# A change to a kernel

A Trainium2 kernel in Tile for eight cores. Each change is traced through the code before it is run; then its result is given, and at the end why.

## The reference

~~~python
import numpy as np
import jax
import jax.numpy as jnp
def _softmax(x, axis=-1):
    return jax.nn.softmax(x, axis=axis)
def _gelu(x):
    return jax.nn.gelu(x, approximate=True)
def _silu(x):
    return jax.nn.silu(x)
def _sigmoid(x):
    return jax.nn.sigmoid(x)
def _layernorm(x, axis=-1, eps=1e-05):
    m = jnp.mean(x, axis=axis, keepdims=True)
    v = jnp.var(x, axis=axis, keepdims=True)
    return (x - m) / jnp.sqrt(v + eps)
def _scatter_add(tgt, idx, src, axis=0):
    return tgt.at[idx].add(src)
def _segment_sum(src, seg, n):
    return jax.ops.segment_sum(src, seg, n)
kernel_name = 'mk_macaron_d1_jaxref_r2_fcdcc5'
def setup_float32(seed: int=0):
    np.random.seed(seed)
    _w = jnp.asarray
    def _L0_attn_setup():
        import jax, jax.numpy as jnp
        import numpy as np
        import math
        B, T, D, H = (2, 1024, 512, 16)
        DH = D // H
        def _rope_tensor(t, dh):
            pos = jnp.arange(t, dtype=jnp.float32)
            angles = pos[:, None] / 10000.0 ** (jnp.arange(0, dh, 2, dtype=jnp.float32) / dh)
            rope = jnp.stack([jnp.cos(angles), jnp.sin(angles)], axis=-1).reshape(t, dh)
            return rope
        def _rotate(x):
            return jnp.stack([-x[..., 1::2], x[..., 0::2]], axis=-1).reshape(x.shape)
        key = jax.random.key(0)
        k1, k2, k3 = jax.random.split(key, 3)
        x = jax.random.normal(k1, (B, T, D), dtype=jnp.float32)
        Wqkv = jax.random.normal(k2, (3 * D, D), dtype=jnp.float32) * 0.02
        bqkv = jnp.zeros((3 * D,), dtype=jnp.float32)
        Wproj = jax.random.normal(k3, (D, D), dtype=jnp.float32) * 0.02
        bproj = jnp.zeros((D,), dtype=jnp.float32)
        return {'x': x, 'Wqkv': Wqkv, 'bqkv': bqkv, 'Wproj': Wproj, 'bproj': bproj}
    _L0_attn_in = _L0_attn_setup()
    def _L0_ffn_setup():
        import jax, jax.numpy as jnp
        import numpy as np
        D_MODEL = 512
        M = 64
        INNER = 16
        key = jax.random.key(0)
        ks = jax.random.split(key, 9)
        def init(k, shape, fan_in):
            bound = 1.0 / np.sqrt(fan_in)
            return jax.random.uniform(k, shape, jnp.float32, -bound, bound)
        x = jax.random.normal(ks[0], (16, 2048, D_MODEL), dtype=jnp.float32)
        Win = init(ks[1], (D_MODEL, M), D_MODEL)
        bin_ = init(ks[2], (M,), D_MODEL)
        W1 = init(ks[3], (M, INNER), 1)
        b1 = init(ks[4], (M, INNER), 1)
        W2 = init(ks[5], (M, INNER), INNER)
        b2 = init(ks[6], (M,), INNER)
        Wout = init(ks[7], (M, D_MODEL), M)
        bout = init(ks[8], (D_MODEL,), M)
        return {'x': x, 'Win': Win, 'bin_': bin_, 'W1': W1, 'b1': b1, 'W2': W2, 'b2': b2, 'Wout': Wout, 'bout': bout}
    _L0_ffn_in = _L0_ffn_setup()
    _d = {'L0_attn_x': _L0_attn_in['x'], 'L0_attn_Wqkv': _L0_attn_in['Wqkv'], 'L0_attn_bqkv': _L0_attn_in['bqkv'], 'L0_attn_Wproj': _L0_attn_in['Wproj'], 'L0_attn_bproj': _L0_attn_in['bproj'], 'L0_ffn_Win': _L0_ffn_in['Win'], 'L0_ffn_bin_': _L0_ffn_in['bin_'], 'L0_ffn_W1': _L0_ffn_in['W1'], 'L0_ffn_b1': _L0_ffn_in['b1'], 'L0_ffn_W2': _L0_ffn_in['W2'], 'L0_ffn_b2': _L0_ffn_in['b2'], 'L0_ffn_Wout': _L0_ffn_in['Wout'], 'L0_ffn_bout': _L0_ffn_in['bout']}
    _x0 = _d['L0_attn_x']
    _d['L0_attn_x'] = jax.random.normal(jax.random.fold_in(jax.random.key(0), 1), (4, 2048, 512), dtype=_x0.dtype)
    del _x0
    return _d
def reference_float32(L0_attn_x, L0_attn_Wqkv, L0_attn_bqkv, L0_attn_Wproj, L0_attn_bproj, L0_ffn_Win, L0_ffn_bin_, L0_ffn_W1, L0_ffn_b1, L0_ffn_W2, L0_ffn_b2, L0_ffn_Wout, L0_ffn_bout):
    def _L0_attn_ref(x, Wqkv, bqkv, Wproj, bproj):
        import jax, jax.numpy as jnp
        import numpy as np
        import math
        B, T, D, H = (2, 1024, 512, 16)
        DH = D // H
        def _rope_tensor(t, dh):
            pos = jnp.arange(t, dtype=jnp.float32)
            angles = pos[:, None] / 10000.0 ** (jnp.arange(0, dh, 2, dtype=jnp.float32) / dh)
            rope = jnp.stack([jnp.cos(angles), jnp.sin(angles)], axis=-1).reshape(t, dh)
            return rope
        def _rotate(x):
            return jnp.stack([-x[..., 1::2], x[..., 0::2]], axis=-1).reshape(x.shape)
        b, t, d = x.shape
        qkv = x @ Wqkv.T + bqkv
        qkv = qkv.reshape(b, t, H, 3 * DH).transpose(0, 2, 1, 3)
        q, k, v = jnp.split(qkv, 3, axis=-1)
        rope = _rope_tensor(t, DH)
        q = q * rope + _rotate(q) * (1.0 - rope)
        k = k * rope + _rotate(k) * (1.0 - rope)
        att = jnp.einsum('bhtd,bhsd->bhts', q, k) * (1.0 / math.sqrt(DH))
        causal = jnp.tril(jnp.ones((t, t), dtype=bool))
        att = jnp.where(causal, att, -jnp.inf)
        att = jax.nn.softmax(att, axis=-1)
        y = jnp.einsum('bhts,bhsd->bhtd', att, v)
        y = y.transpose(0, 2, 1, 3).reshape(b, t, d)
        return y @ Wproj.T + bproj
    def _L0_ffn_ref(x, Win, bin_, W1, b1, W2, b2, Wout, bout):
        import jax, jax.numpy as jnp
        import numpy as np
        D_MODEL = 512
        M = 64
        INNER = 16
        s = jnp.einsum('btd,dm->btm', x, Win) + bin_
        h = jax.nn.relu(s[..., None] * W1 + b1)
        g = jnp.einsum('btmh,mh->btm', h, W2) + b2
        out = jnp.einsum('btm,md->btd', g, Wout) + bout
        return out
    x = L0_attn_x
    x = x + 0.5 * _L0_ffn_ref(_layernorm(x, axis=-1), L0_ffn_Win, L0_ffn_bin_, L0_ffn_W1, L0_ffn_b1, L0_ffn_W2, L0_ffn_b2, L0_ffn_Wout, L0_ffn_bout)
    x = x + _L0_attn_ref(_layernorm(x, axis=-1), L0_attn_Wqkv, L0_attn_bqkv, L0_attn_Wproj, L0_attn_bproj)
    x = x + 0.5 * _L0_ffn_ref(_layernorm(x, axis=-1), L0_ffn_Win, L0_ffn_bin_, L0_ffn_W1, L0_ffn_b1, L0_ffn_W2, L0_ffn_b2, L0_ffn_Wout, L0_ffn_bout)
    return x
_drawn_inputs = setup_float32
def setup_float32(seed=0):
    import zlib
    import numpy as np
    out = dict(_drawn_inputs(seed))
    spreads = {'L0_attn_bqkv': (0.0, 0.1), 'L0_attn_bproj': (0.0, 0.1)}
    factors = {'L0_ffn_bin_': 8.0}
    for name, (base, spread) in spreads.items():
        noise = np.random.default_rng([zlib.crc32(name.encode()), seed]).standard_normal(out[name].shape)
        drawn = base * np.exp(spread * noise) if base else spread * noise
        out[name] = jnp.asarray(drawn.astype(out[name].dtype))
    for name, factor in factors.items():
        out[name] = (out[name] * factor).astype(out[name].dtype)
    return out
def setup_inputs():
    return {k: jnp.asarray(v).astype(jnp.bfloat16) for k, v in setup_float32(0).items()}
def reference(**inputs):
    out = reference_float32(**{k: v.astype(jnp.float32) for k, v in inputs.items()})
    return jax.tree.map(lambda v: v.astype(jnp.bfloat16), out)
~~~

## The kernel

This version passes the check below. Parts that the changes do not touch are left out, as marked.

~~~python
import ml_dtypes
import numpy as np
from concourse import mybir
from concourse.libnrt import (
    TRN2_NUM_CORES_PER_NODE,
    PhysicalAddress,
    get_dma_mask_from_physical,
    logical_to_physical_core_id,
)
F32 = mybir.dt.float32
BF16 = mybir.dt.bfloat16
ACT = mybir.ActivationFunctionType
OP = mybir.AluOpType
POOL = mybir.EngineType.Pool
D = 512
H = 16
DH = 32
NG = 4
NQ = 4
CW = 256
LT = 1024
VW = 33
S_BUFS = 3
W_BUFS = 1
def input_shard_spec():
    return {"L0_attn_x": (("core_a", "core_b"), None, None)}
def _tables():
    d = np.arange(DH)
    c = np.arange(LT)
    rope = np.zeros((2, 128, 2, LT), np.float32)
    mask = np.zeros((2, 128, 2, 64), np.float32)
    i = np.arange(64)
    for r in range(2):
        t = 128 * (c // 64) + 64 * r + c % 64
        ang = t[None, :] / 10000.0 ** ((d - d % 2)[:, None] / DH)
        tab = np.where((d % 2)[:, None] == 0, np.cos(ang), np.sin(ang))
        rope[r, :, 0] = np.tile(tab, (4, 1))
# ... lines 38 to 45 stand in the diff
        rot[k, k + 1] = 1.0
    ones = np.zeros((128, 128), np.float32)
    ones[0] = 1.0
    const = np.stack([np.eye(128, dtype=np.float32), rot, ones], 1)
    return (x.astype(ml_dtypes.bfloat16) for x in (rope, mask, const))
def kernel(tc, ins, outs):
    nc = tc.nc
    ins = {k: v[tuple(slice(None) for _ in v.shape)] for k, v in ins.items()}
    x_in = ins["L0_attn_x"]
    out = outs[0][:, :, :]
    rope_np, mask_np, const_np = _tables()
    rope_d = nc.inline_tensor(rope_np, name="rope_tab")
    mask_d = nc.inline_tensor(mask_np, name="mask_tab")
    const_d = nc.inline_tensor(const_np, name="const_tab")
    nc.scalar.preload_act_table_set("natural_log_exp_and_others")
    from contextlib import ExitStack
    with ExitStack() as es:
        cp = es.enter_context(tc.sbuf_pool(name="cp", bufs=1))
# ... lines 64 to 72 stand in the diff
        recv = [
            nc.dram_tensor(f"recv{q}", [4, 512, D], BF16)[:, :, :] for q in range(NQ)
        ]
        shared = [t[:] for t in (*krecv, *vE, *vO)] + recv
        cc = es.enter_context(
            tc.collective(
                replica_groups=[list(range(8))], shared_outs=shared, sems=2 * NQ
            )
# ... lines 81 to 157 stand in the diff
            pattern=[[-1, 64], [0, 16]],
            compare_op=OP.is_equal,
            fill=0.0,
# ... lines 161 to 170 stand in the diff
        nc.gpsimd.affine_select(
            gw[:, :, 0:64],
            w2c[:].unsqueeze(2).broadcast_to([128, 8, 64]),
            pattern=[[128, 8], [-16, 64]],
            compare_op=OP.is_ge,
            fill=0.0,
            base=0,
            channel_multiplier=1,
        )
        nc.gpsimd.affine_select(
            gw[:, :, 0:64],
            gw[:, :, 0:64],
            pattern=[[-128, 8], [16, 64]],
            compare_op=OP.is_ge,
            fill=0.0,
            base=15,
            channel_multiplier=-1,
# ... lines 188 to 201 stand in the diff
                nc.vector.tensor_copy(dst, src)
        pb = bank()
        for k in range(2):
            nc.tensor.matmul(
                pb[:, k : k + 1], lhsT=brow[:, 1536 + 128 * k : 1664 + 128 * k],
                rhs=onesrow[0:1, 0:1], start=True, stop=True, skip_group_check=True,
            )
        bias_f = cp.tile([128, 2], F32, name="bias_f")
        nc.vector.tensor_copy(bias_f[:], pb[:, 0:2])
        bias_s, bias_g = bias_f[:, 0:1], bias_f[:, 1:2]
        bqk = cp.tile([128, 2, NG], F32, name="bqk")
# ... lines 213 to 219 stand in the diff
                    pb[:, k : k + 1], lhsT=brow[:, 128 * k : 128 * k + 128],
# ... lines 221 to 232 stand in the diff
                    for e in range(3):
                        nc.tensor.transpose(
                            p[:, 128 * e : 128 * e + 128],
                            wq_sb[:, 3 * g + e, 128 * kd : 128 * kd + 128],
                            ident,
                        )
                    evac(
                        wt[:, :, kd, 128 * g : 128 * g + 128].rearrange(
                            "p c (h d) -> p h c d", h=4
# ... lines 242 to 247 stand in the diff
                for k in range(4):
                    nc.tensor.transpose(
                        p[:, 128 * k : 128 * k + 128],
                        wpr_sb[:, k, 128 * kd : 128 * kd + 128],
                        ident,
                    )
                evac(wpt[:, kd, :], p[:, 0:512])
                yield
        def layernorm_t(src, xT):
            st = wp.tile([128, 2, 6], F32, name="st")
            mv = wp.tile([128, 2, 2], F32, name="mv")
            rs = wp.tile([128, 2], F32, name="rs")
# ... lines 260 to 266 stand in the diff
            for j in range(2):
                nc.vector.tensor_scalar(
                    xh[:, j], src[:, j], mv[:, j, 0:1], rs[:, j : j + 1],
                    op0=OP.subtract, op1=OP.mult,
                )
            yield
            for j in range(2):
                p = bank(BF16)
                for kd in range(4):
                    nc.tensor.transpose(
                        p[:, 128 * kd : 128 * kd + 128],
                        xh[:, j, 128 * kd : 128 * kd + 128],
                        ident,
                    )
                evac(
                    xT[:, :, 128 * j : 128 * j + 128],
                    p[:, 0:512].rearrange("p (k c) -> p k c", k=4),
                )
                yield
        def ffn(xT, res, dst):
            p = bank()
            for kd in range(4):
                nc.tensor.matmul(
                    p[:, 0:CW], lhsT=win[:, kd, :], rhs=xT[:, kd, :],
                    start=kd == 0, stop=kd == 3,
                )
            sT = wp.tile([128, CW], BF16, name="sT")
# ... lines 294 to 310 stand in the diff
                yield
            p = bank()
            for k in range(8):
                nc.tensor.matmul(
# ... lines 315 to 333 stand in the diff
        vown = [cp.tile([128, 2, H, VW], BF16, name=f"vown{q}") for q in range(NQ)]
        kall = [cp.tile([128, NG, 4, 128], BF16, name=f"kall{q}") for q in range(NQ)]
        for q in range(NQ):
# ... lines 337 to 402 stand in the diff
            kdst = krecv[q][:].rearrange("p g c -> p (g c)")
            vsrc = vown[q][:].rearrange("p j h e -> p (j h e)")
            for arm in tc.SwitchCoreId([POOL], n=NODE):
                peer = int(arm) ^ 1
                pa = PhysicalAddress.from_phys(peer)
                m = get_dma_mask_from_physical(int(arm), peer)
                for dst, src in (
                    (kdst, ksrc),
                    (vE[q][64:128].rearrange("p j e -> p (j e)"), vsrc[0:64]),
                    (vO[q][0:64].rearrange("p j e -> p (j e)"), vsrc[64:128]),
                ):
                    cc.remote_dma(
                        dst, src, remote_sem=cc.sems[q], pid=pa.pnc, routing_id=pa.rid,
                        dma_engine_mask=m,
                    )
            nc.sync.dma_start(
                out=vE[q][0:64].rearrange("p j e -> p (j e)"), in_=vsrc[0:64]
            )
            nc.sync.dma_start(
                out=vO[q][64:128].rearrange("p j e -> p (j e)"), in_=vsrc[64:128]
            )
        def kcopy(q, own):
            for a in range(2):
                dst = kall[q][:].rearrange("p g (j a) s -> p g j a s", a=2)[:, :, :, a]
                src = kT[q] if own else krecv[q]
                src = src[:].rearrange("p g (j a i) -> p g j a i", j=2, a=2)[:, :, :, a]
                lo = 64 * (a if own else 1 - a)
                nc.vector.tensor_copy(dst[:, :, :, lo : lo + 64], src)
        def arrive(q):
            cc.wait_inc(
                cc.sems[q], 48, acquire=[krecv[q][:], vE[q][:], vO[q][:]]
            )
            kcopy(q, False)
        SC = DH ** -0.5
        pidx = [0]
        def units(q):
            res = []
            for i in range(2 * q):
                res.append([(2 * i, 0, 256, 0), (2 * i + 1, 0, 256, 256)])
            m = 4 * q
            res.append([(m + 1, 64, 192, 0), (m, 0, 256, 192)])
            res.append([(m + 3, 192, 64, 0), (m + 2, 128, 128, 64)])
            return res
        ysb = {}
        rden = {}
        def vblock(m, h):
            t = vE if m % 2 == 0 else vO
            return t[m // 4][:, (m % 4) // 2, VW * h : VW * h + VW]
        def scores(q, g, u):
# ... lines 452 to 458 stand in the diff
                        tiles[h // 2][:, h % 2, off : off + w],
                        lhsT=kall[m // 4][32 * h : 32 * h + 32, g, m % 4, :],
                        rhs=qT[q][32 * h : 32 * h + 32, g, c0 : c0 + w],
                        start=True, stop=True,
                    )
            for pr in range(2):
                nc.scalar.activation(
# ... lines 466 to 485 stand in the diff
            for vi, v in enumerate(us):
                for si, (m, c0, w, off) in enumerate(v):
                    for tt in range(2):
                        if c0 < 128 * tt + 128:
                            n_last[tt] = (vi, si)
            for si, (m, c0, w, off) in enumerate(u):
                for tt in range(2):
                    lo = 128 * tt - c0
                    if lo + 128 <= 0:
                        continue
                    for h in range(4):
                        if lo >= 0:
                            st = pt[:, h, 64 + off + lo : 64 + off + lo + 128]
                        else:
                            st = pt[:, h, 0:128]
                        nc.tensor.matmul(
                            acc[:, tt, h, :], lhsT=st, rhs=vblock(m, 4 * g + h),
                            start=tt not in first, stop=n_last[tt] == (ui, si),
                            skip_group_check=True,
                        )
                    first.add(tt)
            if ui == len(us) - 1:
                rd = rden[q][:, g]
                nc.vector.reciprocal(rd, acc[:, :, :, 32:33])
                nc.vector.tensor_tensor(
                    ysb[q][:].rearrange("p t (h d) -> p t h d", h=H)[
                        :, :, 4 * g : 4 * g + 4, :
                    ],
                    acc[:, :, :, 0:32], rd.broadcast_to([128, 2, 4, 32]), op=OP.mult,
                )
        def post(q):
            y = ysb[q]
            yT = wp.tile([128, 4, CW], BF16, name="yT")
            for j in range(2):
                p = bank(BF16)
                for kd in range(4):
                    nc.tensor.transpose(
                        p[:, 128 * kd : 128 * kd + 128],
                        y[:, j, 128 * kd : 128 * kd + 128], ident,
                    )
                nc.vector.tensor_copy(
                    yT[:, :, 128 * j : 128 * j + 128],
                    p[:, 0:512].rearrange("p (k c) -> p k c", k=4),
# ... lines 529 to 548 stand in the diff
            yield from ffn(xT, x2, o)
            gather(q, o)
        ov = out.rearrange("b (q j a w i) d -> b w q a i j d", q=NQ, j=2, a=2, w=2, i=64)
        def gather(q, o):
            sem = cc.sems[NQ + q]
            for arm in tc.SwitchCoreId([POOL], n=4 * NODE):
                me = int(arm) % NODE
                first = arm.logical - arm.logical % 8
                rank = arm.logical % 8
                peer = logical_to_physical_core_id(first, arm.node_id_4, trn_type="TRN2") % NODE
                if rank:
                    pa = PhysicalAddress.from_phys(peer)
                    dst = recv[q][rank // 2].rearrange(
                        "(j a w i) d -> w a i j d", j=2, a=2, w=2
                    )[rank % 2]
                    for a in range(2):
                        cc.remote_dma(
                            dst[a], o[64 * a : 64 * a + 64], remote_sem=sem, pid=pa.pnc,
                            routing_id=pa.rid, dma_engine_mask=masks8(me, peer),
# ... lines 568 to 570 left out
            with tc.If(pid == 0):
                part = recv[q][0].rearrange("(j a w i) d -> w a i j d", j=2, a=2, w=2)[1]
                for a in range(2):
                    pa_ = slice(64 * a, 64 * a + 64)
# ... lines 575 to 588 left out
        for q in range(NQ):
            ysb[q] = cp.tile([128, 2, D], BF16, name=f"ysb{q}")
            rden[q] = cp.tile([128, NG, 2, 4, 1], F32, name=f"rden{q}")
        x1T = {}
        def prework_a(q):
            xT = wp.tile([128, 4, CW], BF16, name="xT")
            yield from layernorm_t(xt[q], xT)
            yield from ffn(xT, xt[q], x1[q])
            x1T[q] = wp.tile([128, 4, CW], BF16, name="x1T")
            yield from layernorm_t(x1[q], x1T[q])
        def prework_k(q):
            yield from qk(q, x1T[q], 1, kT[q])
            yield from vproj(q, x1T[q])
            kcopy(q, True)
            send(q)
        def prework_q(q):
            yield from qk(q, x1T[q], 0, qT[q])
            arrive(q)
        def drain(gen):
            for _ in gen:
                pass
        def prework(q):
# ... lines 611 to 627 stand in the diff
            nc.gpsimd.memset(t[:, :, 0:64], 0.0)
        steps = []
        for q in range(NQ):
            us = units(q)
            for g in range(NG):
                for ui in range(len(us)):
                    steps.append((q, g, ui, us))
        jobs = {
            0: [prework(2)],
            1: [],
            2: [prework(3), post(0)],
            3: [post(1), post(2)],
        }
        need = {2: [], 3: []}
        queue = []
        def slot():
            while queue:
                try:
                    next(queue[0])
# ... lines 647 to 672 stand in the diff
    return bass.ds(start, size)
~~~

## The check

Each version is built for the chip and then run in the instruction-level simulator with its race detector on. The run must end, and the outputs must be finite and agree with the reference within bounds. A version can fail by a data race, a semaphore race, a deadlock, NaN or inf, wrong values, a read of memory that it has not written, or a refusal by the build. The simulator fills memory that was never written with NaN and refuses most reads of bytes that still belong to an earlier tile. Tile gives a tile its slot at its first write; tiles of one tag take their slots in the order in which the code first writes them, while other ready work may be reordered; a deadlock over slots is found when the kernel is built. The race detector takes semaphore waits and drains, with what follows from them, as order. Queue order serves between TensorE's matmuls and transposes, except in the row-tile case below; on another engine it does not order a compute instruction's write after an earlier compute instruction's read, whatever the distance. It also counts as data races, when nothing orders them, two engines on one PSUM bank and 32-partition quadrant, reads included; two matmuls from different row tiles of one tiling mode into one bank and quadrant; and two Pool instructions in which different Q7 cores both read or both write the same 16 partitions, the cores being counted from each operand's start partition. A wait on an engine's compute instruction covers its earlier compute instructions. Most reads of SBUF or PSUM bytes last written under another tensor's name are refused, padding included.

## Change 1, to the kernel above

~~~diff
--- before.py
+++ after.py
@@ -38,8 +38,8 @@
         rope[r, :, 1] = np.tile(1.0 - tab, (4, 1))
         own = (i[:, None] <= i[None, :]).astype(np.float32)
         other = np.full((64, 64), float(r))
-        mask[r, 0:64, 0], mask[r, 64:128, 0] = own, other
-        mask[r, 0:64, 1], mask[r, 64:128, 1] = other, own
+        mask[r, 0:64, 0], mask[r, 64:128, 0] = other, own
+        mask[r, 0:64, 1], mask[r, 64:128, 1] = own, other
     rot = np.zeros((128, 128), np.float32)
     for k in range(0, 128, 2):
         rot[k + 1, k] = -1.0
@@ -64,9 +64,7 @@
         wp = es.enter_context(tc.sbuf_pool(name="wp", bufs=2))
         early_stack = ExitStack()
         ep = early_stack.enter_context(tc.sbuf_pool(name="ep", bufs=1))
-        ps_s = es.enter_context(tc.psum_pool(name="ps_s", bufs=S_BUFS))
-        ps_a = es.enter_context(tc.psum_pool(name="ps_a", bufs=1))
-        ps_w = es.enter_context(tc.psum_pool(name="ps_w", bufs=W_BUFS))
+        ps_e = early_stack.enter_context(tc.psum_pool(name="ps_e", bufs=8))
         krecv = [cp.tile([128, NG, CW], BF16, name=f"krecv{q}") for q in range(NQ)]
         vE = [cp.tile([128, 2, H * VW], BF16, name=f"vE{q}") for q in range(NQ)]
         vO = [cp.tile([128, 2, H * VW], BF16, name=f"vO{q}") for q in range(NQ)]
@@ -81,77 +79,82 @@
         )
         pid = nc.sync.partition_id()
         r = pid % 2
+        ENG = mybir.EngineType
+        es.enter_context(
+            tc.manual_schedule(
+                engines={ENG.PE, ENG.Activation, ENG.DVE, ENG.Pool, ENG.SP}
+            )
+        )
         const = cp.tile([128, 3, 128], BF16, name="const")
         ident, rotp, onesrow = const[:, 0, :], const[:, 1, :], const[:, 2, :]
-        xv = x_in[0].rearrange("(q j a w i) d -> w a i q j d", q=NQ, j=2, a=2, w=2, i=64)
+        xv = x_in[0].rearrange("(n a w i) d -> w a i n d", n=2 * NQ, a=2, w=2, i=64)
         xall = cp.tile([128, NQ, 2, D], BF16, name="xall")
         xt = [xall[:, q] for q in range(NQ)]
-        for qs in (slice(0, 1), slice(1, NQ)):
+        win = cp.tile([128, 4, 128], BF16, name="win")
+        w1 = cp.tile([64, 16], BF16, name="w1")
+        w2r = cp.tile([8, 128], BF16, name="w2r")
+        brow = ep.tile([1, 1792], BF16, name="brow")
+        exw = cp.tile([128, 8 * 128], BF16, name="exw")
+        gw = cp.tile([128, 8, 128], BF16, name="gw")
+        wout = cp.tile([128, D], BF16, name="wout")
+        bprow = cp.tile([128, D], BF16, name="bprow")
+        wq_sb = ep.tile([128, 12, D], BF16, name="wq_sb")
+        wpr_sb = ep.tile([128, 4, D], BF16, name="wpr_sb")
+        rope = cp.tile([128, 2, LT], BF16, name="rope")
+        mask = cp.tile([128, 2, 64], BF16, name="mask")
+        eps = cp.tile([128, 1], F32, name="eps")
+        def load_x(lo, hi):
             for a in range(2):
-                for q in range(NQ)[qs]:
-                    nc.sync.dma_start(
-                        out=xall[64 * a : 64 * a + 64, q],
-                        in_=xv[bass_ds(r, 1), a, :, q].rearrange("w i j d -> (w i) j d"),
-                    )
-            if qs.start == 0:
-                nc.scalar.dma_start(out=const[:], in_=const_d[:, :, :])
-                win = cp.tile([128, 4, 128], BF16, name="win")
-                nc.gpsimd.memset(win[:, :, 64:128], 0.0)
-                nc.scalar.dma_start(
-                    out=win[:, :, 0:64],
-                    in_=ins["L0_ffn_Win"].rearrange("(k p) m -> p k m", p=128),
-                )
-                w1 = cp.tile([64, 16], BF16, name="w1")
-                nc.scalar.dma_start(out=w1[:], in_=ins["L0_ffn_W1"])
-                w2r = cp.tile([8, 128], BF16, name="w2r")
-                nc.scalar.dma_start(
-                    out=w2r[:],
-                    in_=ins["L0_ffn_W2"].flatten().rearrange("(k p) -> k p", p=128),
-                )
-                brow = ep.tile([1, 1792], BF16, name="brow")
-                nc.vector.memset(brow[:, 1536:1792], 0.0)
-                nc.vector.memset(brow[:, 1600:1601], 1.0)
-                nc.vector.memset(brow[:, 1728:1729], 1.0)
-                nc.sync.dma_start(out=brow[:, 1536:1600], in_=ins["L0_ffn_bin_"].unsqueeze(0))
-                nc.sync.dma_start(out=brow[:, 1664:1728], in_=ins["L0_ffn_b2"].unsqueeze(0))
-                exw = cp.tile([128, 8 * 128], BF16, name="exw")
-                nc.gpsimd.memset(exw[:], 0.0)
-                gw = cp.tile([128, 8, 128], BF16, name="gw")
-                nc.gpsimd.memset(gw[:], 0.0)
-                wout = cp.tile([128, D], BF16, name="wout")
-                nc.gpsimd.memset(wout[:], 0.0)
-                nc.sync.dma_start(out=wout[0:64, :], in_=ins["L0_ffn_Wout"])
                 nc.sync.dma_start(
-                    out=wout[64:65, :], in_=ins["L0_ffn_bout"].unsqueeze(0)
-                )
-                wq_sb = ep.tile([128, 12, D], BF16, name="wq_sb")
-                wqv = ins["L0_attn_Wqkv"].rearrange("(k p) d -> p k d", p=128)
-                for k in range(0, 12, 6):
-                    nc.scalar.dma_start(out=wq_sb[:, k : k + 6], in_=wqv[:, k : k + 6])
-                nc.scalar.dma_start(
-                    out=brow[:, 0:1536].rearrange("o (c n d) -> o c n d", c=3, d=DH),
-                    in_=ins["L0_attn_bqkv"]
-                    .rearrange("(n c d) -> c n d", c=3, d=DH)
-                    .unsqueeze(0),
-                )
-        rope = cp.tile([128, 2, LT], BF16, name="rope")
+                    out=xall[64 * a : 64 * a + 64].rearrange("p q j d -> p (q j) d")[
+                        :, 2 * lo : 2 * hi
+                    ],
+                    in_=xv[bass_ds(r, 1), a, :, 2 * lo : 2 * hi].rearrange(
+                        "w i n d -> (w i) n d"
+                    ),
+                )
+        nc.vector.memset(brow[:, 1536:1792], 0.0)
+        nc.vector.memset(brow[:, 1600:1601], 1.0)
+        nc.vector.memset(brow[:, 1728:1729], 1.0)
+        nc.vector.memset(wout[:], 0.0)
+        nc.vector.memset(exw[:], 0.0)
+        nc.vector.memset(gw[:], 0.0)
+        nc.vector.memset(win[:, :, 64:128], 0.0)
+        nc.vector.memset(eps[:], 1e-5)
+        nc.vector.memset(bprow[:], 0.0)
+        nc.scalar.dma_start(out=const[:], in_=const_d[:, :, :])
+        nc.scalar.dma_start(
+            out=win[:, :, 0:64],
+            in_=ins["L0_ffn_Win"].rearrange("(k p) m -> p k m", p=128),
+        )
+        load_x(0, 1)
+        nc.gpsimd.dma_start(out=w1[:], in_=ins["L0_ffn_W1"])
+        nc.gpsimd.dma_start(
+            out=w2r[:], in_=ins["L0_ffn_W2"].flatten().rearrange("(k p) -> k p", p=128)
+        )
+        nc.gpsimd.dma_start(out=brow[:, 1536:1600], in_=ins["L0_ffn_bin_"].unsqueeze(0))
+        nc.gpsimd.dma_start(out=brow[:, 1664:1728], in_=ins["L0_ffn_b2"].unsqueeze(0))
+        nc.gpsimd.dma_start(out=wout[0:64, :], in_=ins["L0_ffn_Wout"])
+        nc.gpsimd.dma_start(out=wout[64:65, :], in_=ins["L0_ffn_bout"].unsqueeze(0))
+        wqv = ins["L0_attn_Wqkv"].rearrange("(k p) d -> p k d", p=128)
+        nc.sync.dma_start(out=wq_sb[:, 0:6], in_=wqv[:, 0:6])
+        load_x(1, 2)
+        nc.sync.dma_start(out=wq_sb[:, 6:12], in_=wqv[:, 6:12])
         nc.sync.dma_start(
             out=rope[:], in_=rope_d[bass_ds(r, 1)].rearrange("w p k c -> (w p) k c")
         )
-        mask = cp.tile([128, 2, 64], BF16, name="mask")
+        nc.sync.dma_start(
+            out=brow[:, 0:1536].rearrange("o (c n d) -> o c n d", c=3, d=DH),
+            in_=ins["L0_attn_bqkv"].rearrange("(n c d) -> c n d", c=3, d=DH).unsqueeze(0),
+        )
+        load_x(2, NQ)
         nc.sync.dma_start(
             out=mask[:], in_=mask_d[bass_ds(r, 1)].rearrange("w p k c -> (w p) k c")
         )
-        wpr_sb = ep.tile([128, 4, D], BF16, name="wpr_sb")
-        nc.scalar.dma_start(
+        nc.sync.dma_start(
             out=wpr_sb[:], in_=ins["L0_attn_Wproj"].rearrange("(k p) d -> p k d", p=128)
         )
-        bprow = cp.tile([128, D], BF16, name="bprow")
-        nc.gpsimd.memset(bprow[:], 0.0)
-        nc.scalar.dma_start(out=bprow[0:1, :], in_=ins["L0_attn_bproj"].unsqueeze(0))
-        eps = cp.tile([128, 1], F32, name="eps")
-        nc.vector.memset(eps[:], 1e-5)
-        nc.vector.tensor_scalar(wout[:], wout[:], 0.5, None, op0=OP.mult)
+        nc.sync.dma_start(out=bprow[0:1, :], in_=ins["L0_attn_bproj"].unsqueeze(0))
         nc.gpsimd.affine_select(
             exw[0:64, :].rearrange("p (m i) -> p m i", i=16),
             w1[:].unsqueeze(1).broadcast_to([64, 64, 16]),
@@ -161,10 +164,10 @@
             base=0,
             channel_multiplier=1,
         )
-        nc.sync.dma_start(
+        nc.gpsimd.dma_start(
             out=exw[64:65, :], in_=ins["L0_ffn_b1"].flatten().unsqueeze(0)
         )
-        w2p = ps_w.tile([128, 8], BF16, name="wk")
+        w2p = ps_e.tile([128, 8], BF16, name="wk")
         nc.tensor.transpose(w2p[:], w2r[:], ident[0:8, 0:8])
         w2c = cp.tile([128, 8], BF16, name="w2c")
         nc.vector.tensor_copy(w2c[:], w2p[:])
@@ -188,14 +191,19 @@
         )
         early = [True]
         flip = [0]
+        late = {}
+        def width():
+            return 512 if early[0] else 256
         def bank(dt=F32):
-            n = 512 if dt == F32 else 1024
             if early[0]:
-                t = ps_s.tile([128, 2 * n], dt, name="sc")
-                return t[:, 0:n]
-            return ps_w.tile([128, n], dt, name="wk")[:]
+                n = 512 if dt == F32 else 1024
+                return ps_e.tile([128, n], dt, name="wk")[:]
+            flip[0] += 1
+            p = late["w"][:, 256 * (flip[0] % 2) : 256 * (flip[0] % 2) + 256]
+            return p if dt == F32 else p.bitcast(dt)
         def evac(dst, src):
-            flip[0] += 1
+            if early[0]:
+                flip[0] += 1
             if early[0] and flip[0] % 2:
                 nc.scalar.copy(dst, src)
             else:
@@ -213,7 +221,7 @@
         bv = cp.tile([128, H, DH], BF16, name="bv")
         wt = cp.tile([128, 3, 4, D], BF16, name="wt")
         wpt = cp.tile([128, 4, D], BF16, name="wpt")
-        def transpose_weights():
+        def biases():
             pb = bank()
             for k in range(8):
                 nc.tensor.matmul(
@@ -221,12 +229,15 @@
                     rhs=onesrow[0:1, 0:1], start=True, stop=True, skip_group_check=True,
                 )
             nc.vector.tensor_copy(bqk[:].rearrange("p c g -> p (c g)"), pb[:, 0:8])
+            yield
             pb = bank()
             nc.tensor.matmul(
                 pb[:, 0:512], lhsT=onesrow[0:1, :], rhs=brow[:, 1024:1536],
                 start=True, stop=True,
             )
-            nc.vector.tensor_copy(bv[:].rearrange("p h d -> p (h d)"), pb[:, 0:512])
+            nc.scalar.copy(bv[:].rearrange("p h d -> p (h d)"), pb[:, 0:512])
+            yield
+        def transpose_weights():
             for g in range(NG):
                 for kd in range(4):
                     p = bank(BF16)
@@ -242,6 +253,7 @@
                         ),
                         p[:, 0:384].rearrange("p (h c d) -> p h c d", h=4, c=3),
                     )
+                    yield
         def transpose_wproj():
             for kd in range(4):
                 p = bank(BF16)
@@ -260,7 +272,7 @@
             for j in range(2):
                 nc.vector.bn_stats(st[:, j], src[:, j])
                 nc.vector.bn_aggr(mv[:, j], st[:, j])
-            yield
+                yield
             nc.scalar.activation(rs[:], mv[:, :, 1], ACT.Ln, bias=eps[:])
             nc.scalar.activation(rs[:], rs[:], ACT.Exp, scale=-0.5)
             xh = wp.tile([128, 2, D], BF16, name="xh")
@@ -294,17 +306,18 @@
             nc.vector.tensor_scalar(sT[:], p[:, 0:CW], bias_s, None, op0=OP.add)
             yield
             hT = wp.tile([128, 8, CW], BF16, name="hT")
-            for k in range(4):
+            n = width() // CW
+            for k in range(0, 8, n):
                 p = bank()
-                for e in range(2):
+                for e in range(n):
                     nc.tensor.matmul(
                         p[:, CW * e : CW * e + CW],
-                        lhsT=exw[:, 128 * (2 * k + e) : 128 * (2 * k + e) + 128],
+                        lhsT=exw[:, 128 * (k + e) : 128 * (k + e) + 128],
                         rhs=sT[:], start=True, stop=True,
                     )
-                dsth = hT[:, 2 * k : 2 * k + 2, :]
-                srch = p[:, 0:512].rearrange("p (e c) -> p e c", e=2)
-                if early[0] and k % 2:
+                dsth = hT[:, k : k + n, :]
+                srch = p[:, 0 : n * CW].rearrange("p (e c) -> p e c", e=n)
+                if early[0] and k % 4:
                     nc.scalar.activation(dsth, srch, ACT.Relu)
                 else:
                     nc.vector.tensor_scalar(dsth, srch, 0.0, None, op0=OP.max)
@@ -315,19 +328,23 @@
                     p[:, 0:CW], lhsT=gw[:, k, :], rhs=hT[:, k, :],
                     start=k == 0, stop=k == 7,
                 )
-                if k == 3:
+                if k == 3 and not early[0]:
                     yield
             gT = wp.tile([128, CW], BF16, name="gT")
             nc.vector.tensor_scalar(gT[:], p[:, 0:CW], bias_g, None, op0=OP.add)
             yield
+            n = width()
             for j in range(2):
-                p = bank()
-                nc.tensor.matmul(
-                    p[:, 0:D], lhsT=gT[:, 128 * j : 128 * j + 128], rhs=wout[:],
-                    start=True, stop=True,
-                )
-                nc.vector.tensor_tensor(dst[:, j], p[:, 0:D], res[:, j], op=OP.add)
-                yield
+                for c in range(0, D, n):
+                    p = bank()
+                    nc.tensor.matmul(
+                        p[:, 0:n], lhsT=gT[:, 128 * j : 128 * j + 128],
+                        rhs=wout[:, c : c + n], start=True, stop=True,
+                    )
+                    nc.vector.tensor_tensor(
+                        dst[:, j, c : c + n], p[:, 0:n], res[:, j, c : c + n], op=OP.add
+                    )
+                    yield
         x1 = [cp.tile([128, 2, D], F32, name=f"x1_{q}") for q in range(NQ)]
         qT = [cp.tile([128, NG, CW], BF16, name=f"qT{q}") for q in range(NQ)]
         kT = [cp.tile([128, NG, CW], BF16, name=f"kT{q}") for q in range(NQ)]
@@ -337,66 +354,65 @@
             nc.gpsimd.memset(vown[q][:, :, :, 32:33], 1.0)
         def qk(q, xT, c, dstT):
             cs = slice(CW * q, CW * q + CW)
-            for gp in range(2):
+            n = width() // CW
+            for g0 in range(0, NG, n):
+                raw = wp.tile([128, 2, CW], BF16, name="raw")
                 p = bank()
-                raw = wp.tile([128, 2, CW], BF16, name="raw")
-                for e in range(2):
-                    g = 2 * gp + e
+                for e in range(n):
+                    g = g0 + e
+                    pe = p[:, CW * e : CW * e + CW]
                     for kd in range(4):
                         nc.tensor.matmul(
-                            p[:, CW * e : CW * e + CW],
-                            lhsT=wt[:, c, kd, 128 * g : 128 * g + 128],
-                            rhs=xT[:, kd, :],
-                            start=kd == 0, stop=kd == 3,
+                            pe, lhsT=wt[:, c, kd, 128 * g : 128 * g + 128],
+                            rhs=xT[:, kd, :], start=kd == 0, stop=kd == 3,
                         )
                     if early[0]:
                         nc.scalar.activation(
-                            raw[:, e], p[:, CW * e : CW * e + CW], ACT.Identity,
-                            bias=bqk[:, c, g : g + 1],
+                            raw[:, e], pe, ACT.Identity, bias=bqk[:, c, g : g + 1]
                         )
                     else:
                         nc.vector.tensor_scalar(
-                            raw[:, e], p[:, CW * e : CW * e + CW],
-                            bqk[:, c, g : g + 1], None, op0=OP.add,
+                            raw[:, e], pe, bqk[:, c, g : g + 1], None, op0=OP.add
                         )
-                    yield
+                yield
                 t1 = wp.tile([128, 2, CW], BF16, name="t1")
                 nc.gpsimd.tensor_tensor(
-                    t1[:], raw[:],
-                    rope[:, 0, cs].unsqueeze(1).broadcast_to([128, 2, CW]),
+                    t1[:, 0:n], raw[:, 0:n],
+                    rope[:, 0, cs].unsqueeze(1).broadcast_to([128, n, CW]),
                     op=OP.mult,
                 )
                 pr = bank()
                 nc.tensor.matmul(
-                    pr[:, 0:512], lhsT=rotp,
-                    rhs=raw[:].rearrange("p e c -> p (e c)"), start=True, stop=True,
+                    pr[:, 0 : n * CW], lhsT=rotp,
+                    rhs=raw[:, 0:n].rearrange("p e c -> p (e c)"), start=True, stop=True,
                 )
                 t2 = wp.tile([128, 2, CW], BF16, name="t2")
                 nc.vector.tensor_tensor(
-                    t2[:], pr[:, 0:512].rearrange("p (e c) -> p e c", e=2),
-                    rope[:, 1, cs].unsqueeze(1).broadcast_to([128, 2, CW]),
+                    t2[:, 0:n], pr[:, 0 : n * CW].rearrange("p (e c) -> p e c", e=n),
+                    rope[:, 1, cs].unsqueeze(1).broadcast_to([128, n, CW]),
                     op=OP.mult,
                 )
                 yield
                 nc.vector.tensor_tensor(
-                    dstT[:, 2 * gp : 2 * gp + 2, :], t1[:], t2[:], op=OP.add
+                    dstT[:, g0 : g0 + n, :], t1[:, 0:n], t2[:, 0:n], op=OP.add
                 )
         def vproj(q, xT):
+            n = width()
             for j in range(2):
-                p = bank()
-                for kd in range(4):
-                    nc.tensor.matmul(
-                        p[:, 0:D], lhsT=xT[:, kd, 128 * j : 128 * j + 128],
-                        rhs=wt[:, 2, kd, :], start=kd == 0, stop=kd == 3,
-                    )
-                    if kd == 1:
-                        yield
-                nc.vector.tensor_tensor(
-                    vown[q][:, j, :, 0:32],
-                    p[:, 0:D].rearrange("p (h d) -> p h d", h=H),
-                    bv[:], op=OP.add,
-                )
-                yield
+                for c in range(0, D, n):
+                    p = bank()
+                    for kd in range(4):
+                        nc.tensor.matmul(
+                            p[:, 0:n], lhsT=xT[:, kd, 128 * j : 128 * j + 128],
+                            rhs=wt[:, 2, kd, c : c + n], start=kd == 0, stop=kd == 3,
+                        )
+                    h0, h1 = c // DH, (c + n) // DH
+                    nc.vector.tensor_tensor(
+                        vown[q][:, j, h0:h1, 0:32],
+                        p[:, 0:n].rearrange("p (h d) -> p h d", d=DH),
+                        bv[:, h0:h1], op=OP.add,
+                    )
+                    yield
         NODE = TRN2_NUM_CORES_PER_NODE
         def send(q):
             ksrc = kT[q][:].rearrange("p g c -> p (g c)")
@@ -452,7 +468,7 @@
             width = sum(s[2] for s in u)
             pt = ptile[pidx[0] % NP]
             pidx[0] += 1
-            tiles = [ps_s.tile([128, 2, 512], F32, name="sc") for _ in range(2)]
+            tiles = [late["s"].tile([128, 2, 512], F32, name="sc") for _ in range(2)]
             for m, c0, w, off in u:
                 for h in range(4):
                     nc.tensor.matmul(
@@ -466,20 +482,20 @@
                     pt[:, 2 * pr : 2 * pr + 2, 64 : 64 + width],
                     tiles[pr][:, :, 0:width], ACT.Exp, scale=SC,
                 )
-            for m, c0, w, off in u:
-                if m >= 4 * q:
-                    dia = pt[:, :, 64 + off : 128 + off]
-                    nc.gpsimd.tensor_tensor(
-                        dia, dia,
-                        mask[:, m % 2, :].unsqueeze(1).broadcast_to([128, 4, 64]),
-                        op=OP.mult,
-                    )
+            if u[0][0] >= 4 * q:
+                b = u[1][3]
+                dia = pt[:, :, 64 : 64 + 2 * b].rearrange("p h (b c) -> p h b c", b=2)
+                dia = dia[:, :, :, 0:64]
+                nc.gpsimd.tensor_tensor(
+                    dia, dia, mask[:].unsqueeze(1).broadcast_to([128, 4, 2, 64]),
+                    op=OP.mult,
+                )
             return pt
         accs = {}
         def values(q, g, ui, us, pt):
             u = us[ui]
             if ui == 0:
-                accs[0] = ps_a.tile([128, 2, 4, VW], F32, name="acc")
+                accs[0] = late["a"].tile([128, 2, 4, VW], F32, name="acc")
                 accs[1] = set()
             acc, first = accs[0], accs[1]
             n_last = {}
@@ -529,20 +545,23 @@
                 )
                 yield
             x2 = wp.tile([128, 2, D], F32, name="x2")
+            n = width()
             for j in range(2):
-                p = bank()
-                for kd in range(4):
+                for c in range(0, D, n):
+                    p = bank()
+                    for kd in range(4):
+                        nc.tensor.matmul(
+                            p[:, 0:n], lhsT=yT[:, kd, 128 * j : 128 * j + 128],
+                            rhs=wpt[:, kd, c : c + n], start=kd == 0, stop=False,
+                        )
                     nc.tensor.matmul(
-                        p[:, 0:D], lhsT=yT[:, kd, 128 * j : 128 * j + 128],
-                        rhs=wpt[:, kd, :], start=kd == 0, stop=False,
-                    )
-                    if kd == 1:
-                        yield
-                nc.tensor.matmul(
-                    p[:, 0:D], lhsT=onesrow, rhs=bprow[:], start=False, stop=True
-                )
-                nc.vector.tensor_tensor(x2[:, j], p[:, 0:D], x1[q][:, j], op=OP.add)
-                yield
+                        p[:, 0:n], lhsT=onesrow, rhs=bprow[:, c : c + n],
+                        start=False, stop=True,
+                    )
+                    nc.vector.tensor_tensor(
+                        x2[:, j, c : c + n], p[:, 0:n], x1[q][:, j, c : c + n], op=OP.add
+                    )
+                    yield
             xT = wp.tile([128, 4, CW], BF16, name="xT")
             yield from layernorm_t(x2, xT)
             o = wp.tile([128, 2, D], BF16, name="o")
@@ -611,17 +630,36 @@
             yield from prework_a(q)
             yield from prework_k(q)
             yield from prework_q(q)
-        drain(prework_a(0))
-        transpose_weights()
-        drain(prework_k(0))
-        drain(prework_a(1))
-        drain(prework_k(1))
-        drain(prework_q(0))
-        drain(transpose_wproj())
+        def chain(*gens):
+            for gen in gens:
+                yield from gen
+        def together(*gens):
+            gens = list(gens)
+            while gens:
+                for gen in list(gens):
+                    try:
+                        next(gen)
+                    except StopIteration:
+                        gens.remove(gen)
+        c1 = prework_a(1)
+        wts = transpose_weights()
+        c0 = prework_a(0)
+        for k, _ in enumerate(c0):
+            next(wts, None)
+            if k >= 6:
+                next(c1, None)
+        drain(wts)
+        drain(biases())
+        together(prework_k(0), c1)
+        together(prework_k(1), prework_q(0), transpose_wproj())
         drain(prework_q(1))
         early[0] = False
         early_stack.close()
         lp = es.enter_context(tc.sbuf_pool(name="lp", bufs=1))
+        late["s"] = es.enter_context(tc.psum_pool(name="ps_s", bufs=S_BUFS))
+        late["a"] = es.enter_context(tc.psum_pool(name="ps_a", bufs=1))
+        late["p"] = es.enter_context(tc.psum_pool(name="ps_w", bufs=W_BUFS))
+        late["w"] = late["p"].tile([128, 512], F32, name="wk")
         NP = 5
         ptile = [lp.tile([128, 4, 576], BF16, name=f"pt{k}") for k in range(NP)]
         for t in ptile:
@@ -647,26 +685,23 @@
                     return
                 except StopIteration:
                     queue.pop(0)
-        ENG = mybir.EngineType
-        order = {ENG.PE, ENG.Activation, ENG.DVE, ENG.Pool}
         LAG = 2
-        with tc.manual_schedule(engines=order):
-            pts = []
-            for n, (q, g, ui, us) in enumerate(steps):
-                if g == 0 and ui == 0:
-                    while queue and q >= 2:
-                        slot()
-                if g == 0 and ui == min(3, len(us) - 1):
-                    queue.extend(jobs[q])
-                pts.append(scores(q, g, us[ui]))
-                slot()
-                if n >= LAG:
-                    values(*steps[n - LAG], pts[n - LAG])
-                slot()
-            for n in range(len(steps) - LAG, len(steps)):
-                values(*steps[n], pts[n])
-            while queue:
-                slot()
+        pts = []
+        for n, (q, g, ui, us) in enumerate(steps):
+            if g == 0 and ui == 0:
+                while queue and q >= 2:
+                    slot()
+            if g == 0 and ui == min(3, len(us) - 1):
+                queue.extend(jobs[q])
+            pts.append(scores(q, g, us[ui]))
+            slot()
+            if n >= LAG:
+                values(*steps[n - LAG], pts[n - LAG])
+            slot()
+        for n in range(len(steps) - LAG, len(steps)):
+            values(*steps[n], pts[n])
+        while queue:
+            slot()
         drain(post(NQ - 1))
 def bass_ds(start, size):
     import concourse.bass as bass
~~~

### Trace

1. Hunks in order.
   - Mask table: the two index planes swap.
   - PSUM: `ps_s`, `ps_a` and `ps_w` give way to `ps_e` (bufs=8, tag "wk") in `early_stack`.
   - Load section: `manual_schedule` now covers all of it, SP included. Tiles are hoisted, x is viewed as `n`, memsets move to DVE, DMAs move between queues, and several lines are removed.
   - `w2p` moves to `ps_e`.
   - `bank()`: late calls use halves of one tile `late["w"]`. `width()` is new.
   - `biases` is split out of `transpose_weights`, and yields move.
   - `ffn`, `qk`, `vproj` and `post` loop over column chunks.
   - `scores` applies one mask multiply per diagonal unit.
   - Prework generators are interleaved, late pools open after `early_stack.close()`, and the main loop loses its own `manual_schedule`.

2. Mask. Does each plane still meet its block? The first diagonal unit is `[(m + 1, 64, 192, 0), (m, 0, 256, 192)]`, so `b = u[1][3]` is 192. `pt[:, :, 64:448]` splits into two runs of 192, and the first 64 columns of each are kept: starts 64 and 256, which are offsets 0 (odd block m+1) and 192 (even block m). Plane 0 is now `other, own`, the former odd plane; plane 1 is the former even one. The second unit has b = 64, starts 64 and 128, for m+3 (odd) and m+2 (even). Off-diagonal units have u[0][0] at most 4q-2, so `if u[0][0] >= 4 * q` skips them. The planes match. The operand has three free dims (4, 2, 64) in SBUF, which suits Pool.

3. PSUM space. Early: 8 tiles of 2 KiB (512 F32 or 1024 BF16) fill 8 banks. Late: `sc` takes 4 KiB x 3 = 6 banks, `acc` is 2*4*33*4 = 1056 B in 1 bank, and `late["w"]` takes 1. The sum is 8, opened after `early_stack.close()` releases the first pool.

4. Load of x. The old row split `(q j a w i)` becomes `(n a w i)` with n = 2q + j. `load_x(0, 1)` fills n 0:2, `load_x(1, 2)` n 2:4 and `load_x(2, NQ)` n 4:8. The destination `p (q j) d` has the same order, and all 8 blocks are loaded.

5. Memsets and partial DMAs. `win[:, :, 64:128]` is zeroed and `0:64` loaded. `brow[:, 1536:1792]` is zeroed, given its ones, then loaded at 1536:1600 and 1664:1728. `wout` is zeroed, then rows 0:64 and row 64 are loaded. `exw` and `gw` are zeroed before their `affine_select`; `bprow` is zeroed before its row 0. Every byte has a writer in its own tensor before a read.

6. Removed lines in that hunk. Besides moved DMAs and memsets, this goes: `nc.vector.tensor_scalar(wout[:], wout[:], 0.5, None, op0=OP.mult)`. What else supplies the 0.5 of `x + 0.5 * _L0_ffn_ref(...)`? Added text after the `bprow` load runs straight into `affine_select` on `exw`. The hunk's 82 new lines can be counted in full, and none scales `wout`.

7. Could the factor sit downstream? The output of `ffn` is `dst[:, j, c : c + n]` = `p[:, 0:n]` + `res[...]` with `op=OP.add`. `gT` is p plus `bias_g`. `w2c` is a plain `tensor_copy` of the transposed W2, and `gw` only selects from it. `bias_f` is a plain copy of the bias matmul. Row 64 of `gT` is the 1.0 from `brow` 1728, multiplying the unscaled `bout` row. Lines left out are unchanged and belonged to a version in which `wout` was halved, so they cannot hold a second factor. Both ffn calls therefore add the whole ffn.

8. Size of the error. s has spread near sqrt(512)*0.0255 = 0.58. g sums 16 terms with W2 within 0.25, giving about 0.35. The output sums 64 terms with Wout spread 0.072, roughly 0.2, plus `bout` up to 0.125. Half of that, about 0.1, is added in excess twice to an output of order 1. That is several percent to ten percent, far above bf16 rounding near 0.4 percent. The values stay finite.

9. Shared late bank. Could a `start=True` in one half harm an open group in the other? By the Trainium skill's PSUM page, `first_mm` clears the bits of the whole 2 KiB bank over the written quadrants. An open group would suffer only if another `bank()` were taken inside it. The `gw` group yields at k = 3 when late, but `slot()` advances only `queue[0]`, and the scores and values between use other banks. A DVE read of one half beside a PE write of the other lies within one tile, and Tile serializes such pairs by bank. `p.bitcast(dt)` turns 256 F32 columns into the 512 BF16 ones used.

10. Chunked loops late: n = 256 gives c = 0, 256. `vproj` uses h0:h1 = 0:8, then 8:16. `qk` has n = 1 and g0 = 0..3, and only `raw[:, 0:1]` is written and read. `hT` takes k = 0..7. Early: n = 512 or 2, matching the old shapes.

11. Slots in program order. Can a third tile of a bufs=2 tag come before the first one's last reader? During `together(prework_k(1), prework_q(0), ...)` each generator holds one `raw`, `t1` and `t2`, and issues its `add` before the next loop's tiles. `c0` and `c1` each hold one `st` and one `xh`. `x1T` has two tiles until `prework_q(1)` ends, and a third appears only in `prework(2)`. No cycle is seen.

12. Exchange order. `send(0)` ends `prework_k(0)`, before any `arrive(0)`, and `send(1)` is issued before `arrive(1)`. Every core runs this same order, so the waits of 48 can be met.

13. Weighing. One fault is found and it is certain on every schedule: the halving of `wout` is gone and nothing replaces it. No race, slot cycle or unwritten read stands before it. The forecast is a run that ends with finite outputs off by about a tenth, beyond any bound fit for bf16.

Verdict before the run: it gives wrong values (chance of passing: 4 in 100).

### Result

The version gave wrong values.

~~~text
AssertionError: relative error 1.982619e-01 > 2e-2
assert 0.19826188512063952 < 0.02
~~~

## Trying a fix

Steps 6 and 7 found this fault: with the in-place halving of `wout` gone, both `ffn` calls add their whole result. The message's 0.19826 against 2e-2 is two excess halves that largely line up, about twice the tenth of step 8.

~~~diff
--- before.py
+++ after.py
@@ -156,4 +156,5 @@
         )
         nc.sync.dma_start(out=bprow[0:1, :], in_=ins["L0_attn_bproj"].unsqueeze(0))
+        nc.vector.tensor_scalar(wout[:], wout[:], 0.5, None, op0=OP.mult)
         nc.gpsimd.affine_select(
             exw[0:64, :].rearrange("p (m i) -> p m i", i=16),
~~~

The multiply stands after both DMAs into `wout` and before any matmul that reads it, so rows 0:64 and the `bout` row 64 are halved once, exactly in bf16. Tile adds the waits. On the fixed DVE order it waits only for DVE's own earlier memset of `wout` and for Pool-queue DMAs that need nothing later from DVE, so no cycle arises. No tile is added. The small risk is a second value error hidden beneath 0.198. Chance of passing: 93 in 100.

The patched version passed the check.

The pass confirms that the lost halving was the whole failure; it was not run on a chip. That the two excess halves largely line up is inferred, not shown by the message. The patch cures the fault, reverts one line and keeps the rest of the change. On the fixed DVE order, later DVE work stands behind a wait for the `wout` loads. The line could also stand anywhere between the load of `wout[64:65, :]` and the first `ffn`.

## Why change 1 failed

The rule comes from the reference and the code: the reference's factor must reach every term of the `ffn` result exactly once. Where it is folded into a weight in place, each part is scaled after that part's load and before its first use.

Before the change, the multiply stood after the memset of `wout` and the loads of both its parts, matrix and bias, so each of the two `ffn` calls added half its result.

A chip would return the same wrong sums, since the arithmetic itself is wrong.

The trace in hindsight. The forecast was right. Step 6 decided it by finding the lost 0.5 multiply, and step 7 closed the ways in which the factor could return.

Step 6 is false in "The hunk's 82 new lines": 82 is the after side of `@@ -81,77 +79,82 @@`, made of 62 added lines and 20 context lines. Its finding stands on the 62.

Step 8 is false in "several percent to ten percent", as is step 13 in "off by about a tenth": the message gives 0.198, about twice that and nearly ten times the bound.

Step 7 leaned on left-out lines by inference. The pass of the patched version bears it out, and with it the closures of steps 2 to 5 and 9 to 12 as far as the simulator goes. No second fault showed.

To carry over. When a load or setup section is rewritten and reordered, pair each removed line that computes, rather than moves or clears, with its new place. For a constant folded into a weight, follow the reference's factor to the line that applies it. If that line scales the weight in place, see that it comes after the load of what it scales.
